# A change to a kernel

A Trainium2 kernel in raw Bass. Each change is traced through the code before it is run; then its result is given, and at the end why.

## The inputs

From the reference program:

~~~python
kernel_name = 'mk_conv_seq_d1_conv_nchw512_dae8b6'
_drawn_inputs = setup_inputs
def setup_inputs(seed: int = 0):
    np.random.seed(seed)
    _w = jnp.asarray
    def _rec_inputs():
        import jax
        import jax.numpy as jnp
        _gk = jax.random.key(seed)
        x = 7.22e-05 + 1 * jax.random.normal(jax.random.fold_in(_gk, 1), (16, 512, 32, 32), jnp.float32)
        return x
    x = _rec_inputs()
    def _L0_conv_setup():
        import jax, jax.numpy as jnp
        import numpy as np
        N_HEADS = 8
        key = jax.random.key(seed)
        k1, k2, k3 = jax.random.split(key, 3)
        B, C, H, W = (16, 512, 32, 32)
        x = jax.random.normal(k1, (B, C, H, W), dtype=jnp.float32)
        w_qkv = jax.random.normal(k2, (C, 3 * C), dtype=jnp.float32) * C ** (-0.5)
        b_qkv = jnp.zeros((3 * C,), dtype=jnp.float32)
        w_proj = jax.random.normal(k3, (C, C), dtype=jnp.float32) * C ** (-0.5)
        b_proj = jnp.zeros((C,), dtype=jnp.float32)
        return {'x': x, 'w_qkv': w_qkv, 'b_qkv': b_qkv, 'w_proj': w_proj, 'b_proj': b_proj}
    _L0_conv_all = _L0_conv_setup()
    _L0_conv_in = {k: v for k, v in _L0_conv_all.items() if k in ('w_qkv', 'b_qkv', 'w_proj', 'b_proj', )}
    del _L0_conv_all
    return {
        "x": x,
        "L0_conv_w_qkv": _L0_conv_in["w_qkv"],
        "L0_conv_b_qkv": _L0_conv_in["b_qkv"],
        "L0_conv_w_proj": _L0_conv_in["w_proj"],
        "L0_conv_b_proj": _L0_conv_in["b_proj"],
    }
def setup_inputs(seed=0):
    import zlib
    import numpy as np
    out = dict(_drawn_inputs(seed))
    spreads = {'L0_conv_b_qkv': (0.0, 0.1), 'L0_conv_b_proj': (0.0, 0.1)}
    factors = {}
    for name, (base, spread) in spreads.items():
        noise = np.random.default_rng([zlib.crc32(name.encode()), seed]).standard_normal(out[name].shape)
        drawn = base * np.exp(spread * noise) if base else spread * noise
        out[name] = jnp.asarray(drawn.astype(out[name].dtype))
    for name, factor in factors.items():
        out[name] = (out[name] * factor).astype(out[name].dtype)
    return out
~~~

## The kernel

This version passes the check below. Parts that the changes do not touch are left out, as marked.

~~~python
import concourse.bass as bass
from concourse import mybir
from contextlib import ExitStack
def attention_kernel(nc, x, w_qkv, b_qkv, w_proj, b_proj, out):
    f32, f32r = mybir.dt.float32, mybir.dt.float32r
    ACT = mybir.ActivationFunctionType
    ALU = mybir.AluOpType
    AXX = mybir.AxisListType.X
    P = 128
    BATCH, C, S = x.shape
    HEADS = 8
    D = C // HEADS
    SCALE = float(D) ** -0.5
    KT = C // P
    NH = 2
    HALF = S // NH
    IT = S // P
    UNITS = HEADS * IT
    HALVES = HEADS * NH
    RING = 3
    CHUNKS = KT * NH
    MOVES = 5
    TERMS = [(k, i, j) for k in range(KT) for i, j in ((0, 0), (0, 1), (1, 0))]
    NT = len(TERMS)
    GROUP = {0: ("v", 3), 6: ("out", -8), 8: ("out", -7), 14: ("out", -6), 16: ("out", -5),
# ... lines 26 to 28 left out
    for head in range(HEADS):
        for n in range(NH):
            GROUP[8 * head + 2 + 2 * n] = ("qk", 2 * (head + 2) + n)
    PER_BATCH = {"qk": 16, "v": 8, "out": 8}
    QK0, V0, MAX0 = 4, 3, 6
    V_HEADS = [0, 1, 2, 3, 6, 7, 4, 5]
    V_SLOT = [2, 3, 4, 5, 2, 3, 0, 1]
    V_FROM = (2, 0)
    X_SPLIT = {44 + c: c for c in range(CHUNKS)}
    X_LOAD = {40: (0, 1, 2)} | {42 + c: (c,) for c in range(RING, CHUNKS)}
    X_SLOT = [sum(c % RING == i for c in range(CHUNKS)) for i in range(RING)]
    OS_SPLIT = {1: (0, 0), 2: (0, 1), 3: (0, 2), 4: (0, 3), 18: (1, 0), 19: (1, 1), 20: (1, 2), 21: (1, 3)}
    RES_LOAD = {3: (0, 1), 11: (2,), 12: (3,), 35: (4,), 36: (5,), 43: (6,), 44: (7,)}
    OUT_STORE = {8: 0, 10: 1, 16: 2, 18: 3, 40: 4, 42: 5, 48: 6, 50: 7}
    W_PARTS = 5
    def x_chunk(b, c):
        k, n = c % KT, c // KT
        return x[b, k * P:(k + 1) * P, n * HALF:(n + 1) * HALF]
    def tile_of(t, b, g):
        n, m = g // KT, g % KT
        return t[b, m * P:(m + 1) * P, n * HALF:(n + 1) * HALF]
    def cols(n):
        return slice(n * HALF, (n + 1) * HALF)
    class Body:
        def __init__(self, b, first=False, final=False, drain=False):
            self.b, self.first, self.drain = b, first, drain
            self.before, self.now, self.ahead = not first, not drain, not final and not drain
        def on(self, i, per):
            return self.before if i < 0 else self.now if i < per else self.ahead
        def at(self, per, i):
            if isinstance(self.b, int):
                return per * self.b + i if per * self.b + i > 0 else None
            assert per + i > 0
            return per * self.b + i
        def slot(self, unit, e):
            sums = (unit + 2) // 4
            return 2 * unit + e + (max(1, sums) if self.first and unit >= 0 else sums)
        def sum_slot(self, half):
            return 0 if self.drain else self.slot(4 * half + 5, 1) + 1
# ... lines 68 to 71 left out
                    return kind, i, e
            return None, 0, 0
    SLOTS = 2 * UNITS + HALVES
    def bodies(engine, body):
        body(Body(0, first=True))
        with engine.Fori(1, BATCH - 1) as b:
            body(Body(b))
        body(Body(BATCH - 1, final=True))
        body(Body(BATCH, drain=True))
    ctx = ExitStack()
    with ctx:
        def sb(name, shape, dt=f32):
            return ctx.enter_context(nc.sbuf_tensor(name, shape, dt))
        def sem(name):
            return ctx.enter_context(nc.semaphore(name))
        def dram(name, shape):
            return nc.dram_tensor(name, shape, f32, kind="Internal").ap()
        wq_d = dram("wq_d", [HEADS, P, 2, KT, P])
        wv_d = dram("wv_d", [2, P, 2, KT, 4 * D])
# ... lines 91 to 95 left out
        wp = [sb(f"wp_{s}", [P, KT, C], f32r) for s in "hl"]
        xs = [sb(f"x_{s}", [P, KT, S], f32r) for s in "hl"]
        v_hl = sb("v_hl", [P, IT, 6, P], f32r)
# ... lines 99 to 110 left out
        ring = [sb(f"ring{i}", [P, HALF]) for i in range(RING)]
        stage = [sb(f"stage{i}", [P, HALF]) for i in range(2)]
        tmp = sb("tmp", [P, NH, HALF])
        rinv = sb("rinv", [P, NH, HALF])
# ... lines 115 to 121 left out
        bqk = sb("bqk", [P, HEADS])
        bv = sb("bv", [P, KT])
        bp = sb("bp", [P, KT])
        W = 3 * C
        o_flat = o[:].rearrange("p a b -> p (a b)")
        os_flat = os_hl[:].rearrange("p i a b -> p (i a b)")
        p_hl_flat = p_hl[:].rearrange("p i a b -> p (i a b)")
        w_stage = [o_flat[:, k % 2 * W:(k % 2 + 1) * W].rearrange("p (h c) -> p h c", h=HEADS) for k in range(KT)]
        w_split = [(os_flat, p_hl_flat)[k % 2] for k in range(KT)]
        wp_stage = o_flat[:, 0:KT * C].rearrange("p (k n) -> p k n", k=KT)
        x_stage = [p[:, c, :] for c in range(4)] + [t[:] for t in ring] + [o_flat[:, 2 * W:2 * W + HALF]]
        X_FIRST = [k + n * KT for k in range(KT) for n in range(NH)]
        st = [ctx.enter_context(nc.psum_tensor(f"st{i}", [P, HALF], f32)) for i in range(RING)]
        s1 = ctx.enter_context(nc.psum_tensor("s1", [P, S], f32))
        ps_o = ctx.enter_context(nc.psum_tensor("ps_o", [P, HALF], f32))
        acc = ctx.enter_context(nc.psum_tensor("acc", [P, HALF], f32))
        ps_g = ctx.enter_context(nc.psum_tensor("ps_g", [P, HALF], f32))
        qk_banks = [ps_o, acc, st[0], st[1]]
        v_banks = [ps_g, st[2], ps_o]
        const_loaded = sem("const_loaded")
        x_staged = [sem(f"x_staged{c}") for c in range(CHUNKS)]
        w_loaded = [sem(f"w_loaded{k}") for k in range(KT)]
        wp_loaded = sem("wp_loaded")
        w_high = sem("w_high")
        w_low = sem("w_low")
        w_stored = [sem(f"w_stored{i}") for i in range(2)]
        ready = sem("ready")
        bias_done = sem("bias_done")
        wq_loaded = [sem(f"wq_loaded{i}") for i in range(2)]
        wv_loaded = sem("wv_loaded")
        x_loaded = [sem(f"x_loaded{i}") for i in range(RING)]
        x_high = sem("x_high")
        x_low = sem("x_low")
        qk_done = sem("qk_done")
        h_done = sem("h_done")
        l_done = sem("l_done")
        moved = [sem(f"moved{i}") for i in range(2)]
        q2_filled = [sem(f"q2_filled{i}") for i in range(NH)]
        s1_done = sem("s1_done")
# ... lines 161 to 178 left out
        v_done = sem("v_done")
        vh_done = sem("vh_done")
# ... lines 181 to 185 left out
        res_loaded = [sem(f"res_loaded{i}") for i in range(2)]
        stored = [sem(f"stored{i}") for i in range(2)]
        def w_parts(k):
            qk = [w_split[k][:, s * HEADS * P:(s + 1) * HEADS * P].rearrange("p (h c) -> p h c", h=HEADS)
                  for s in range(2)]
            v = [w_split[k][:, 2 * HEADS * P + s * C:2 * HEADS * P + (s + 1) * C].rearrange("p (h d) -> p h d", h=HEADS)
                 for s in range(2)]
            return [([t[:, :, 0:D] for t in qk], w_stage[k][:, :, 0:D], SCALE),
                    ([t[:, :, D:P] for t in qk], w_stage[k][:, :, D:P], 1.0)] + [
                    ([t[:, to:to + count, :] for t in v],
                     w_stage[k][:, V_HEADS[to]:V_HEADS[to] + count, P:P + D], 1.0)
                    for to, count in ((0, 4), (4, 2), (6, 2))]
        def v_place(i):
            half, pair = i // 4 % 2, i % 4
            return v_hl[:, 2 * pair:2 * pair + 2, V_FROM[half]:V_FROM[half] + 4, :]
        def half_rows(half):
            at = half // 2 % 2 * D
            return slice(at, at + D), slice(D - at, P - at)
        block = ctx.enter_context(nc.Block())
        @block.sync
        def _(sp):
            def move_head(head):
                i = head % 2
                for dst, src in ((k1[i][0:D, :], qk_h[D:P, :]), (q1[i][0:D, :], qk_h[0:D, :]),
                                 (k1[i][D:P, :], qk_h[D:P, :]), (q1[i][D:P, :], qk_l[0:D, :]),
                                 (k2[i][D:P, :], qk_l[D:P, :])):
                    sp.dma_start(dst.bitcast(f32), src.bitcast(f32)).then_inc(moved[i], 16)
            def fill_q2(head, n):
                sp.dma_start(q2[D:P, cols(n)].bitcast(f32), q1[head % 2][0:D, cols(n)].bitcast(f32)
                             ).then_inc(q2_filled[n], 16)
            def store_max(n):
                sp.dma_start(max_d[n].rearrange("(p t) -> p t", p=P), nm[:, 4 * n:4 * n + 4].bitcast(f32)
                             ).then_inc(max_stored[n], 16)
            def load_max(n):
                sp.dma_start(q2[0:1, cols(n)].bitcast(f32), max_d[n:n + 1, :]).then_inc(max_loaded[n], 16)
            def load_wq(head):
                sp.dma_start(wq[head % 2][:].bitcast(f32), wq_d[head % HEADS]).then_inc(wq_loaded[head % 2], 16)
            def load_wv(half):
                sp.dma_start(wv[:].bitcast(f32), wv_d[half]).then_inc(wv_loaded, 16)
            def store_w(k):
                for s in range(2):
                    qk = w_split[k][:, s * HEADS * P:(s + 1) * HEADS * P].rearrange("p (h c) -> p h c", h=HEADS)
                    v = w_split[k][:, 2 * HEADS * P + s * C:2 * HEADS * P + (s + 1) * C]
                    sp.dma_start(wq_d[:, :, s, k, :].rearrange("h p c -> p h c"), qk.bitcast(f32)
                                 ).then_inc(w_stored[k % 2], 16)
                    sp.dma_start(wv_d[:, :, s, k, :].rearrange("a p c -> p a c"),
                                 v.rearrange("p (a c) -> p a c", a=2).bitcast(f32)).then_inc(w_stored[k % 2], 16)
            for i in range(2):
                sp.sem_inc(stored[i], 16)
            sp.sem_inc(st_done, 1)
            sp.sem_inc(st_free, 1)
            for k in range(KT):
                if k >= 2:
                    sp.wait_ge(w_low, W_PARTS * (k - 1))
                sp.dma_start(w_stage[k], w_qkv[k * P:(k + 1) * P, :].rearrange("p (h c) -> p h c", h=HEADS)
                             ).then_inc(w_loaded[k], 16)
                for c in (k, k + KT):
                    sp.dma_start(x_stage[c], x_chunk(0, c)).then_inc(x_staged[c], 16)
                if k >= 2:
                    store_w(k - 2)
            bq = b_qkv.rearrange("(h c) -> c h", c=3 * D)
            sp.dma_start(bqk[:], bq[0:P, :], allow_slow_non_contiguous=True).then_inc(const_loaded, 16)
            bvv = b_qkv.rearrange("(k a c) -> a c k", a=2, c=3 * D)
            for a in range(2):
                sp.dma_start(bv[a * D:(a + 1) * D, :], bvv[a, 2 * D:3 * D, :],
                             allow_slow_non_contiguous=True).then_inc(const_loaded, 16)
            sp.dma_start(bp[:], b_proj.rearrange("(m c) -> c m", c=P),
                         allow_slow_non_contiguous=True).then_inc(const_loaded, 16)
            for k in (2, 3):
                sp.wait_ge(w_low, W_PARTS * (k + 1))
                store_w(k)
            sp.dma_start(wp_stage, w_proj.rearrange("(k p) n -> p k n", p=P)).then_inc(wp_loaded, 16)
            for i in range(2):
                sp.wait_ge(w_stored[i], 16 * 4 * 2)
            load_wq(0)
            load_wq(1)
            load_wv(0)
            sp.wait_ge(l_done, 2)
            move_head(0)
            sp.wait_ge(qk_done, 2)
            load_wq(2)
            sp.wait_ge(moved[0], 16 * MOVES)
            fill_q2(0, 0)
            sp.wait_ge(max_done, 4)
            store_max(0)
            sp.wait_ge(max_stored[0], 16)
            load_max(0)
            def body(B):
                b, at = B.b, B.at
                for U in range(UNITS):
# ... lines 276 to 323 left out
                    if U == 36 and B.ahead:
                        sp.wait_ge(v_done, at(8, 8))
                        load_wv(0)
                    for c in X_LOAD.get(U, ()) if B.ahead else ():
                        sp.wait_ge(x_low, at(CHUNKS, CHUNKS + max(0, c - RING + 1)))
                        sp.dma_start(ring[c % RING][:], x_chunk(b + 1, c)).then_inc(x_loaded[c % RING], 16)
                    for g in RES_LOAD.get(U, ()) if B.before else ():
                        sp.wait_ge(stored[g % 2], at(16 * KT, 16 * (g // 2) + 16 - 16 * KT))
                        sp.dma_start(stage[g % 2][:], tile_of(x, b - 1, g)).then_inc(res_loaded[g % 2], 16)
                    if U in OUT_STORE and B.before:
                        g = OUT_STORE[U]
                        sp.wait_ge(out_ready, at(8, g + 1 - 8))
                        sp.dma_start(tile_of(out, b - 1, g), stage[g % 2][:]).then_inc(stored[g % 2], 16)
            bodies(sp, body)
            for i in range(2):
                sp.wait_ge(stored[i], 16 * KT * BATCH + 16)
        @block.tensor
        def _(pe):
            def product(bank, left, right, terms):
                for e in terms:
                    k, i, j = TERMS[e]
                    mm = nc.tensor.matmul(bank[:], left(i, k), right(j, k), start=e == 0, stop=e == NT - 1)
                return mm
            def project_qk(bank, head, n, terms):
                return product(bank, lambda i, k: wq[head % 2][:, i, k, :],
                               lambda j, k: xs[j][:, k, cols(n)], terms)
            def project_out(bank, g, terms):
                m = g % KT
                return product(bank, lambda i, k: wp[i][:, k, m * P:(m + 1) * P],
                               lambda j, k: os_hl[:, j, k, :], terms)
            def project_v(bank, pair, tile):
                for e in range(NT):
                    k, i, j = TERMS[e]
                    at = (2 * pair + tile) * P
                    mm = nc.tensor.matmul(bank[:, tile * 4 * D:(tile + 1) * 4 * D], xs[j][:, k, at:at + P],
                                          wv[:, i, k, :], start=e == 0, stop=e == NT - 1)
                return mm
            def first_scores(head, it):
                for n in range(NH):
                    mm = nc.tensor.matmul(s1[:, cols(n)], q1[head % 2][:, it // 4 * HALF + it % 4:(it // 4 + 1) * HALF:4],
                                          k1[head % 2][:, cols(n)], start=True, stop=True)
                return mm
            pe.wait_ge(x_low, CHUNKS)
            for i in range(QK0):
                if i % 2 == 0:
                    pe.wait_ge(wq_loaded[i // 2], 16)
                project_qk(qk_banks[i], i // 2, i % 2, range(NT)).then_inc(qk_done, 1)
            pe.wait_ge(wp_loaded, 16)
            pe.wait_ge(const_loaded, 16 * 4)
            for m in range(KT):
                for k in range(KT):
                    mm = nc.tensor.matmul(s1[:, m:m + 1], wp_stage[:, k, m * P:(m + 1) * P], bv[:, k:k + 1],
                                          start=k == 0, stop=k == KT - 1)
            mm.then_inc(s1_done, 1)
            pe.wait_ge(wv_loaded, 16)
            for i in range(V0):
                if i == 2:
                    pe.wait_ge(l_done, 1)
                project_v(v_banks[i], i, 0)
                project_v(v_banks[i], i, 1).then_inc(v_done, 1)
            pe.wait_ge(moved[0], 16 * MOVES)
            pe.wait_ge(bias_done, 2)
            for it in range(MAX0):
                if it:
                    pe.wait_ge(max_done, it)
                first_scores(0, it).then_inc(s1_done, 1)
            pe.wait_ge(l_done, QK0)
            pe.wait_ge(vl_done, V0)
            pe.wait_ge(ready, 1)
            def body(B):
                b, at = B.b, B.at
                held = None if B.first else ("out", -9) if B.drain else ("v", 2)
                for U in range(UNITS):
# ... lines 397 to 419 left out
                    if kind and e == 0 and held:
                        if held[0] == "qk":
                            pe.wait_ge(l_done, at(16, held[1] + 1))
                        elif held[0] == "v":
                            pe.wait_ge(vl_done, at(8, held[1] + 1))
# ... lines 425 to 427 left out
                    if kind == "qk":
                        head, n = divmod(i, 2)
                        if e == 0:
                            pe.wait_ge(wq_loaded[head % 2], at(16 * HEADS // 2, 16 * (head // 2 + 1)))
                            if head == HEADS:
                                pe.wait_ge(x_low, at(CHUNKS, CHUNKS + KT * (n + 1)))
                        mm = project_qk(ps_g, head, n, part)
                        if e == 1:
                            mm.then_inc(qk_done, 1)
                    elif kind == "v":
                        if e == 0 and i % 4 == 0:
                            pe.wait_ge(wv_loaded, at(16 * 2, 16 * (i // 4 + 1)))
                        mm = project_v(ps_g, i % 4, e)
                        if e == 1:
                            mm.then_inc(v_done, 1)
                    elif kind == "out":
                        if e == 0 and i % 4 == 0:
# ... lines 445 to 457 left out
                    if B.on(unit := U - 1, UNITS):
# ... lines 459 to 463 left out
                        for e in range(2):
                            slot = unit % 2 * 2 + e
                            values = v_hl[:, 2 * pair + e, V_SLOT[head], :]
                            pe.wait_ge(pl_done, at(2 * UNITS, 2 * unit + e + 1))
                            nc.tensor.matmul(ps_o[:], values, p_h[:, slot, :],
                                             start=pair == 0 and e == 0, stop=False)
                            mm = nc.tensor.matmul(ps_o[:], values, p_l[:, slot, :],
                                                  start=False, stop=pair == 3 and e == 1)
                        mm.then_inc(pv_done, 1)
            bodies(pe, body)
        @block.scalar
        def _(act):
            def qk_high(head, n, bank):
                nc.scalar.activation(qk_h[:, cols(n)], bank[:], ACT.Identity,
                                     bias=bqk[:, head % HEADS:head % HEADS + 1], scale=1.0).then_inc(h_done, 1)
            def v_high(i, bank):
                nc.scalar.activation(v_place(i)[:, :, :, 0:D], bank[:].rearrange("p (j a d) -> p j a d", j=2, a=4),
                                     ACT.Copy).then_inc(vh_done, 1)
            def split_x(c, src):
                nc.scalar.activation(xs[0][:, c % KT, cols(c // KT)], src, ACT.Copy).then_inc(x_high, 1)
            for k in range(KT):
                act.wait_ge(w_loaded[k], 16)
                if k >= 2:
                    act.wait_ge(w_stored[k % 2], 16 * 4)
                for dst, src, scale in w_parts(k):
                    nc.scalar.activation(dst[0], src, ACT.Copy, scale=scale).then_inc(w_high, 1)
                for c in (k, k + KT):
                    act.wait_ge(x_staged[c], 16)
                    split_x(c, x_stage[c])
            act.wait_ge(wp_loaded, 16)
            for i in range(2):
                nc.scalar.activation(wp[0][:, 2 * i:2 * i + 2, :], wp_stage[:, 2 * i:2 * i + 2, :],
                                     ACT.Copy).then_inc(w_high, 1)
            act.wait_ge(bias_done, 1)
            for i in range(QK0):
                if i == 2:
                    for j in range(V0):
                        act.wait_ge(v_done, j + 1)
                        v_high(j, v_banks[j])
                    act.wait_ge(moved[0], 16 * MOVES)
                act.wait_ge(qk_done, i + 1)
                qk_high(i // 2, i % 2, qk_banks[i])
            def body(B):
                b, at = B.b, B.at
                for U in range(UNITS):
                    h, u = divmod(U, IT)
                    if U % 4 == 1 and B.on(half := (U - 5) // 4, HALVES):
                        rows, other = half_rows(half)
                        act.wait_ge(pv_done, at(UNITS, 4 * half + 4))
                        if (v := at(8, 2 * (half // 4) + half % 2 - 1)) is not None:
                            act.wait_ge(norm_done, v)
                        nc.scalar.copy(tmp[rows, half % 2, :], ps_o[other, :]).then_inc(half_moved, 1)
                    if B.now:
                        for e in range(2):
                            slot, to = B.slot(U, e), U % 2 * 2 + e
                            act.wait_ge(st_done, at(SLOTS, slot + 1))
                            if (v := at(2 * UNITS, 2 * (U - 2) + e + 1)) is not None:
                                act.wait_ge(acc_done, v)
                                act.wait_ge(pl_done, v)
                            nc.scalar.activation(p[:, to, :], st[slot % RING][:], ACT.Exp)
                            if e == 0 and (v := at(UNITS, U - 1)) is not None:
                                act.wait_ge(pv_done, v)
                            nc.scalar.activation(p_h[:, to, :], st[slot % RING][:], ACT.Exp).then_inc(st_free, 1)
                    kind, i, e = B.group(U)
                    if kind == "qk" and e == 1:
                        head, n = divmod(i, 2)
                        act.wait_ge(qk_done, at(16, i + 1))
                        if n == 0:
                            act.wait_ge(moved[(head - 1) % 2],
                                        at(16 * MOVES * HEADS // 2, 16 * MOVES * ((head - 1) // 2 + 1)))
                        qk_high(head, n, ps_g)
                    if kind == "v" and e == 1:
                        act.wait_ge(v_done, at(8, i + 1))
                        if (v := at(UNITS, (-16, 16, 48)[i // 4])) is not None:
                            act.wait_ge(pv_done, v)
                        v_high(i, ps_g)
                    if U % 4 == 0 and B.on(half := (U - 4) // 4, HALVES):
                        act.wait_ge(acc_done, at(2 * UNITS, 8 * half + 8))
                        nc.scalar.copy(acc_h[:], acc[:]).then_inc(acch_done, 1)
                    if U % 4 == 1 and B.on(half := (U - 5) // 4, HALVES):
                        slot, n = B.sum_slot(half), half % 2
                        if (v := at(16 * HEADS, 16 * (half // 2))) is not None:
                            act.wait_ge(row_stored[n], v)
                        act.wait_ge(st_done, at(SLOTS, slot + 1))
                        nc.scalar.copy(sum_row[32 * n:32 * n + 1, :], st[slot % RING][32 * n:32 * n + 1, :]
                                       ).then_inc(st_free, 1)
                    if U in X_SPLIT and B.ahead:
                        c = X_SPLIT[U]
                        i = c % RING
                        act.wait_ge(x_loaded[i], at(16 * X_SLOT[i], 16 * (c // RING + 1)))
                        act.wait_ge(qk_done, at(16, 15 + c // KT))
                        split_x(c, ring[i][:])
                    if U in OS_SPLIT and B.before:
                        n, k = OS_SPLIT[U]
                        act.wait_ge(norm_done, at(8, 2 * k + n + 1 - 8))
                        if (n, k) == (1, 0):
                            act.wait_ge(prod_done, at(8, KT - 8))
                        nc.scalar.copy(os_h[:, k, :], o[:, k, cols(n)]).then_inc(osh_done, 1)
            bodies(act, body)
        @block.vector
        def _(dve):
            def qk_low(head, n, bank):
                nc.vector.scalar_tensor_tensor(out=qk_l[:, cols(n)], in0=bank[:],
                                               scalar=bqk[:, head % HEADS:head % HEADS + 1],
                                               in1=qk_h[:, cols(n)].bitcast(f32),
                                               op0=ALU.add, op1=ALU.subtract).then_inc(l_done, 1)
            def v_low(i, bank):
                v = v_place(i)
                nc.vector.tensor_tensor(v[:, :, :, D:P], bank[:].rearrange("p (j a d) -> p j a d", j=2, a=4),
                                        v[:, :, :, 0:D].bitcast(f32), ALU.subtract).then_inc(vl_done, 1)
            def add_probs(B, unit, e):
                probs = p[:, unit % 2 * 2 + e, :]
                dve.wait_ge(st_free, B.at(SLOTS, B.slot(unit, e) + 1))
                if unit % 4 == 0 and e == 0:
                    if (v := B.at(HALVES, unit // 4)) is not None:
                        dve.wait_ge(accl_done, v)
                    nc.vector.tensor_copy(acc[:], probs).then_inc(acc_done, 1)
                else:
                    dve.wait_ge(acc_done, B.at(2 * UNITS, 2 * unit + e))
                    nc.vector.tensor_tensor(acc[:], acc[:], probs, ALU.add).then_inc(acc_done, 1)
            def maximum(it):
                nc.vector.tensor_reduce(nm[:, it:it + 1], s1[:], AXX, ALU.max, negate=True).then_inc(max_done, 1)
            nc.vector.memset(ones[:].bitcast(f32), 1.0)
            nc.vector.memset(q2[0:D, :].bitcast(f32), 0.0)
            for i in range(2):
                nc.vector.memset(k2[i][0:D, :].bitcast(f32), 0.0)
            for k in range(KT):
                for part, (dst, src, scale) in enumerate(w_parts(k)):
                    dve.wait_ge(w_high, W_PARTS * k + part + 1)
                    nc.vector.scalar_tensor_tensor(out=dst[1], in0=src, scalar=scale, in1=dst[0].bitcast(f32),
                                                   op0=ALU.mult, op1=ALU.subtract).then_inc(w_low, 1)
            for i in range(2):
                nc.vector.memset(k2[i][0:1, :].bitcast(f32), 1.0).then_inc(ready, 1)
            dve.wait_ge(const_loaded, 16 * 4)
            nc.vector.tensor_scalar(bqk[0:D, :], bqk[0:D, :], SCALE, None, ALU.mult).then_inc(bias_done, 1)
            for i in range(2):
                dve.wait_ge(w_high, W_PARTS * KT + i + 1)
                nc.vector.tensor_tensor(wp[1][:, 2 * i:2 * i + 2, :], wp_stage[:, 2 * i:2 * i + 2, :],
                                        wp[0][:, 2 * i:2 * i + 2, :].bitcast(f32), ALU.subtract).then_inc(w_low, 1)
            dve.wait_ge(bias_done, 1)
            dve.wait_ge(s1_done, 1)
            nc.vector.tensor_tensor(bp[:], s1[:, 0:KT], bp[:], ALU.add).then_inc(bias_done, 1)
            for i in range(QK0):
                if i == 2:
                    for j in range(V0):
                        dve.wait_ge(vh_done, j + 1)
                        v_low(j, v_banks[j])
                dve.wait_ge(h_done, i + 1)
                qk_low(i // 2, i % 2, qk_banks[i])
            for it in range(MAX0):
                dve.wait_ge(s1_done, it + 2)
                maximum(it)
            def body(B):
                b, at = B.b, B.at
                for U in range(UNITS):
                    h, u = divmod(U, IT)
                    if U % 4 == 1 and B.on(half := (U - 5) // 4, HALVES):
                        rows, _ = half_rows(half)
                        dve.wait_ge(acch_done, at(HALVES, half + 1))
                        nc.vector.tensor_tensor(acc_l[:], acc[:], acc_h[:].bitcast(f32), ALU.subtract
                                                ).then_inc(accl_done, 1)
                        dve.wait_ge(half_moved, at(HALVES, half + 1))
                        nc.vector.tensor_tensor(tmp[rows, half % 2, :], ps_o[rows, :], tmp[rows, half % 2, :],
                                                ALU.add).then_inc(half_done, 1)
                    if B.on(unit := U - 1, UNITS):
                        add_probs(B, unit, 0)
                    if B.on(event := U + MAX0, UNITS):
                        head, it = divmod(event, IT)
                        if it % 4 == 0 and (v := at(16 * HEADS, 16 * head)) is not None:
                            dve.wait_ge(max_stored[it // 4], v)
                        dve.wait_ge(s1_done, at(UNITS, event + 2))
                        maximum(it)
                    if B.on(unit := U - 1, UNITS):
                        add_probs(B, unit, 1)
                    if U % 4 == 0 and B.on(half := (U - 8) // 4, HALVES):
                        n = half % 2
                        dve.wait_ge(s64_loaded[n], at(16 * HEADS, 16 * (half // 2 + 1)))
                        nc.vector.reciprocal(r64[n][:], s64[n][:]).then_inc(recip_done, 1)
                    kind, i, e = B.group(U)
                    if kind == "qk" and e == 1:
                        dve.wait_ge(h_done, at(16, i + 1))
                        qk_low(i // 2, i % 2, ps_g)
                    if kind == "v" and e == 1:
                        dve.wait_ge(vh_done, at(8, i + 1))
                        v_low(i, ps_g)
                    if kind == "out" and e == 1:
                        g = i + 8
                        dve.wait_ge(prod_done, at(8, i + 1))
                        dve.wait_ge(res_loaded[g % 2], at(16 * KT, 16 * (g // 2 + 1) - 16 * KT))
                        nc.vector.scalar_tensor_tensor(out=stage[g % 2][:], in0=ps_g[:],
                                                       scalar=bp[:, g % KT:g % KT + 1], in1=stage[g % 2][:],
                                                       op0=ALU.add, op1=ALU.add).then_inc(out_ready, 1)
            bodies(dve, body)
        @block.gpsimd
        def _(pool):
            def split_x(c, src):
                k, n = c % KT, c // KT
                nc.gpsimd.tensor_tensor(xs[1][:, k, cols(n)], src, xs[0][:, k, cols(n)].bitcast(f32),
                                        ALU.subtract).then_inc(x_low, 1)
            for i, c in enumerate(X_FIRST):
                pool.wait_ge(x_high, i + 1)
                split_x(c, x_stage[c])
            def body(B):
                b, at = B.b, B.at
                for U in range(UNITS):
                    if B.now:
                        for e in range(2):
                            to = U % 2 * 2 + e
                            pool.wait_ge(st_free, at(SLOTS, B.slot(U, e) + 1))
                            if e == 0 and (v := at(UNITS, U - 1)) is not None:
                                pool.wait_ge(pv_done, v)
                            nc.gpsimd.tensor_tensor(p_l[:, to, :], p[:, to, :], p_h[:, to, :].bitcast(f32),
                                                    ALU.subtract).then_inc(pl_done, 1)
                    if U % 16 in (3, 7) and B.on(pair := (U - 19) // 16, KT):
                        n = U % 16 // 4
                        pool.wait_ge(half_done, at(HALVES, 4 * pair + 2 + n + 1))
                        for odd in range(2):
                            pool.wait_ge(rinv_loaded[2 * odd + n], at(16 * KT, 16 * (pair + 1)))
                        nc.gpsimd.tensor_tensor(o[:, pair % KT, cols(n)], tmp[:, n, :], rinv[:, n, :],
                                                ALU.mult).then_inc(norm_done, 1)
                    if U in X_SPLIT and B.ahead:
                        c = X_SPLIT[U]
                        pool.wait_ge(x_high, at(CHUNKS, CHUNKS + c + 1))
                        split_x(c, ring[c % RING][:])
                    if U in OS_SPLIT and B.before:
                        n, k = OS_SPLIT[U]
                        pool.wait_ge(osh_done, at(8, 4 * n + k + 1 - 8))
                        nc.gpsimd.tensor_tensor(os_l[:, k, :], o[:, k, cols(n)], os_h[:, k, :].bitcast(f32),
                                                ALU.subtract).then_inc(osl_done, 1)
            bodies(pool, body)
def kernel(x, L0_conv_w_qkv, L0_conv_b_qkv, L0_conv_w_proj, L0_conv_b_proj):
    import numpy as np
    import concourse.bacc as bacc
    from concourse.bass_utils import run_bass_kernel_spmd
    x = np.asarray(x)
    batch, channels, height, width = x.shape
    arrays = {
        "x_in": np.ascontiguousarray(x).reshape(batch, channels, height * width),
        "w_qkv_in": np.ascontiguousarray(L0_conv_w_qkv),
        "b_qkv_in": np.ascontiguousarray(L0_conv_b_qkv),
        "w_proj_in": np.ascontiguousarray(L0_conv_w_proj),
        "b_proj_in": np.ascontiguousarray(L0_conv_b_proj),
    }
    nc = bacc.Bacc("TRN2", target_bir_lowering=False, num_devices=1)
    ins = [nc.dram_tensor(n, a.shape, mybir.dt.from_np(a.dtype), kind="ExternalInput").ap()
           for n, a in arrays.items()]
    out = nc.dram_tensor("out", arrays["x_in"].shape, mybir.dt.float32, kind="ExternalOutput").ap()
    attention_kernel(nc, *ins, out)
    result = run_bass_kernel_spmd(nc, [arrays], core_ids=[0])
    return result.results[0]["out"].reshape(x.shape)
~~~

## The check

Each version is built for the chip and then run in the instruction-level simulator with its race detector on. The run must end, and the outputs must be finite and agree with the reference within bounds. A version can fail by a data race, a semaphore race, a deadlock, NaN or inf, wrong values, a read of memory that it has not written, or a refusal by the build. The simulator fills memory that was never written with NaN and refuses most reads of bytes that still belong to an earlier tile.

## Change 1, to the kernel above

~~~diff
--- before.py
+++ after.py
@@ -56,10 +56,7 @@
         def on(self, i, per):
             return self.before if i < 0 else self.now if i < per else self.ahead
         def at(self, per, i):
-            if isinstance(self.b, int):
-                return per * self.b + i if per * self.b + i > 0 else None
-            assert per + i > 0
-            return per * self.b + i
+            return per * self.b + i if per * self.b + i > 0 else None
         def slot(self, unit, e):
             sums = (unit + 2) // 4
             return 2 * unit + e + (max(1, sums) if self.first and unit >= 0 else sums)
@@ -72,12 +69,9 @@
                     return kind, i, e
             return None, 0, 0
     SLOTS = 2 * UNITS + HALVES
-    def bodies(engine, body):
-        body(Body(0, first=True))
-        with engine.Fori(1, BATCH - 1) as b:
-            body(Body(b))
-        body(Body(BATCH - 1, final=True))
-        body(Body(BATCH, drain=True))
+    def bodies(body):
+        for b in range(BATCH + 1):
+            body(Body(b, first=b == 0, final=b == BATCH - 1, drain=b == BATCH))
     ctx = ExitStack()
     with ctx:
         def sb(name, shape, dt=f32):
@@ -126,10 +120,19 @@
         o_flat = o[:].rearrange("p a b -> p (a b)")
         os_flat = os_hl[:].rearrange("p i a b -> p (i a b)")
         p_hl_flat = p_hl[:].rearrange("p i a b -> p (i a b)")
-        w_stage = [o_flat[:, k % 2 * W:(k % 2 + 1) * W].rearrange("p (h c) -> p h c", h=HEADS) for k in range(KT)]
-        w_split = [(os_flat, p_hl_flat)[k % 2] for k in range(KT)]
-        wp_stage = o_flat[:, 0:KT * C].rearrange("p (k n) -> p k n", k=KT)
-        x_stage = [p[:, c, :] for c in range(4)] + [t[:] for t in ring] + [o_flat[:, 2 * W:2 * W + HALF]]
+        p_flat = p[:].rearrange("p a b -> p (a b)")
+        v_flat = v_hl[:].rearrange("p j s c -> p (j s c)")
+        wp_flat = [t[:].rearrange("p k c -> p (k c)") for t in wp]
+        w_stage = [t.rearrange("p (h c) -> p h c", h=HEADS)
+                   for t in (o_flat[:, 0:W], o_flat[:, W:2 * W], p_flat[:, 0:W], o_flat[:, 0:W])]
+        QKW = 2 * HEADS * P
+        w_split = [(os_flat[:, 0:QKW], os_flat[:, QKW:2 * W]), (p_hl_flat[:, 0:QKW], p_hl_flat[:, QKW:2 * W]),
+                   (wp_flat[0], wp_flat[1][:, 0:2 * C]), (v_flat[:, 0:QKW], v_flat[:, QKW:2 * W])]
+        qk_split = [t.rearrange("p (s h c) -> p s h c", s=2, h=HEADS) for t, _ in w_split]
+        v_split = [t.rearrange("p (s h d) -> p s h d", s=2, h=HEADS) for _, t in w_split]
+        wp_stage = o_flat[:, W:W + KT * C].rearrange("p (k n) -> p k n", k=KT)
+        x_stage = [t[:] for t in ring] + [tmp[:, n, :] for n in range(NH)] + [rinv[:, n, :] for n in range(NH)] + [
+            p_flat[:, W:W + HALF]]
         X_FIRST = [k + n * KT for k in range(KT) for n in range(NH)]
         st = [ctx.enter_context(nc.psum_tensor(f"st{i}", [P, HALF], f32)) for i in range(RING)]
         s1 = ctx.enter_context(nc.psum_tensor("s1", [P, S], f32))
@@ -144,8 +147,9 @@
         wp_loaded = sem("wp_loaded")
         w_high = sem("w_high")
         w_low = sem("w_low")
-        w_stored = [sem(f"w_stored{i}") for i in range(2)]
+        w_stored = [sem(f"w_stored{k}") for k in range(KT)]
         ready = sem("ready")
+        bias_summed = sem("bias_summed")
         bias_done = sem("bias_done")
         wq_loaded = [sem(f"wq_loaded{i}") for i in range(2)]
         wv_loaded = sem("wv_loaded")
@@ -186,10 +190,7 @@
         res_loaded = [sem(f"res_loaded{i}") for i in range(2)]
         stored = [sem(f"stored{i}") for i in range(2)]
         def w_parts(k):
-            qk = [w_split[k][:, s * HEADS * P:(s + 1) * HEADS * P].rearrange("p (h c) -> p h c", h=HEADS)
-                  for s in range(2)]
-            v = [w_split[k][:, 2 * HEADS * P + s * C:2 * HEADS * P + (s + 1) * C].rearrange("p (h d) -> p h d", h=HEADS)
-                 for s in range(2)]
+            qk, v = [qk_split[k][:, s] for s in range(2)], [v_split[k][:, s] for s in range(2)]
             return [([t[:, :, 0:D] for t in qk], w_stage[k][:, :, 0:D], SCALE),
                     ([t[:, :, D:P] for t in qk], w_stage[k][:, :, D:P], 1.0)] + [
                     ([t[:, to:to + count, :] for t in v],
@@ -224,25 +225,22 @@
                 sp.dma_start(wv[:].bitcast(f32), wv_d[half]).then_inc(wv_loaded, 16)
             def store_w(k):
                 for s in range(2):
-                    qk = w_split[k][:, s * HEADS * P:(s + 1) * HEADS * P].rearrange("p (h c) -> p h c", h=HEADS)
-                    v = w_split[k][:, 2 * HEADS * P + s * C:2 * HEADS * P + (s + 1) * C]
-                    sp.dma_start(wq_d[:, :, s, k, :].rearrange("h p c -> p h c"), qk.bitcast(f32)
-                                 ).then_inc(w_stored[k % 2], 16)
-                    sp.dma_start(wv_d[:, :, s, k, :].rearrange("a p c -> p a c"),
-                                 v.rearrange("p (a c) -> p a c", a=2).bitcast(f32)).then_inc(w_stored[k % 2], 16)
+                    sp.dma_start(wq_d[:, :, s, k, :].rearrange("h p c -> p h c"), qk_split[k][:, s].bitcast(f32)
+                                 ).then_inc(w_stored[k], 16)
+                    sp.dma_start(wv_d[:, :, s, k, :].rearrange("a p (h d) -> p a h d", h=4),
+                                 v_split[k][:, s].rearrange("p (a h) d -> p a h d", a=2).bitcast(f32)
+                                 ).then_inc(w_stored[k], 16)
             for i in range(2):
                 sp.sem_inc(stored[i], 16)
             sp.sem_inc(st_done, 1)
             sp.sem_inc(st_free, 1)
             for k in range(KT):
-                if k >= 2:
-                    sp.wait_ge(w_low, W_PARTS * (k - 1))
+                if k == 3:
+                    sp.wait_ge(w_low, W_PARTS)
                 sp.dma_start(w_stage[k], w_qkv[k * P:(k + 1) * P, :].rearrange("p (h c) -> p h c", h=HEADS)
                              ).then_inc(w_loaded[k], 16)
                 for c in (k, k + KT):
                     sp.dma_start(x_stage[c], x_chunk(0, c)).then_inc(x_staged[c], 16)
-                if k >= 2:
-                    store_w(k - 2)
             bq = b_qkv.rearrange("(h c) -> c h", c=3 * D)
             sp.dma_start(bqk[:], bq[0:P, :], allow_slow_non_contiguous=True).then_inc(const_loaded, 16)
             bvv = b_qkv.rearrange("(k a c) -> a c k", a=2, c=3 * D)
@@ -251,18 +249,15 @@
                              allow_slow_non_contiguous=True).then_inc(const_loaded, 16)
             sp.dma_start(bp[:], b_proj.rearrange("(m c) -> c m", c=P),
                          allow_slow_non_contiguous=True).then_inc(const_loaded, 16)
-            for k in (2, 3):
+            for k in range(KT):
                 sp.wait_ge(w_low, W_PARTS * (k + 1))
                 store_w(k)
-            sp.dma_start(wp_stage, w_proj.rearrange("(k p) n -> p k n", p=P)).then_inc(wp_loaded, 16)
-            for i in range(2):
-                sp.wait_ge(w_stored[i], 16 * 4 * 2)
-            load_wq(0)
-            load_wq(1)
-            load_wv(0)
             sp.wait_ge(l_done, 2)
             move_head(0)
-            sp.wait_ge(qk_done, 2)
+            for k in range(KT):
+                sp.wait_ge(w_stored[k], 16 * 4)
+            load_wv(0)
+            sp.dma_start(wp_stage, w_proj.rearrange("(k p) n -> p k n", p=P)).then_inc(wp_loaded, 16)
             load_wq(2)
             sp.wait_ge(moved[0], 16 * MOVES)
             fill_q2(0, 0)
@@ -334,7 +329,7 @@
                         g = OUT_STORE[U]
                         sp.wait_ge(out_ready, at(8, g + 1 - 8))
                         sp.dma_start(tile_of(out, b - 1, g), stage[g % 2][:]).then_inc(stored[g % 2], 16)
-            bodies(sp, body)
+            bodies(body)
             for i in range(2):
                 sp.wait_ge(stored[i], 16 * KT * BATCH + 16)
         @block.tensor
@@ -363,30 +358,33 @@
                     mm = nc.tensor.matmul(s1[:, cols(n)], q1[head % 2][:, it // 4 * HALF + it % 4:(it // 4 + 1) * HALF:4],
                                           k1[head % 2][:, cols(n)], start=True, stop=True)
                 return mm
-            pe.wait_ge(x_low, CHUNKS)
-            for i in range(QK0):
-                if i % 2 == 0:
-                    pe.wait_ge(wq_loaded[i // 2], 16)
-                project_qk(qk_banks[i], i // 2, i % 2, range(NT)).then_inc(qk_done, 1)
-            pe.wait_ge(wp_loaded, 16)
-            pe.wait_ge(const_loaded, 16 * 4)
-            for m in range(KT):
-                for k in range(KT):
-                    mm = nc.tensor.matmul(s1[:, m:m + 1], wp_stage[:, k, m * P:(m + 1) * P], bv[:, k:k + 1],
-                                          start=k == 0, stop=k == KT - 1)
-            mm.then_inc(s1_done, 1)
-            pe.wait_ge(wv_loaded, 16)
-            for i in range(V0):
-                if i == 2:
-                    pe.wait_ge(l_done, 1)
-                project_v(v_banks[i], i, 0)
-                project_v(v_banks[i], i, 1).then_inc(v_done, 1)
+            for k in range(KT):
+                pe.wait_ge(x_low, NH * (k + 1))
+                pe.wait_ge(w_low, W_PARTS * k + 2)
+                for i in range(QK0):
+                    for e in range(k * NT // KT, (k + 1) * NT // KT):
+                        _, half, part = TERMS[e]
+                        mm = nc.tensor.matmul(qk_banks[i][:], qk_split[k][:, half, i // 2, :], xs[part][:, k, cols(i % 2)],
+                                              start=e == 0, stop=e == NT - 1)
+                    if k == KT - 1:
+                        mm.then_inc(qk_done, 1)
             pe.wait_ge(moved[0], 16 * MOVES)
-            pe.wait_ge(bias_done, 2)
             for it in range(MAX0):
                 if it:
                     pe.wait_ge(max_done, it)
                 first_scores(0, it).then_inc(s1_done, 1)
+                if it == 3:
+                    pe.wait_ge(wv_loaded, 16)
+                    for i in range(V0):
+                        project_v(v_banks[i], i, 0)
+                        project_v(v_banks[i], i, 1).then_inc(v_done, 1)
+                    pe.wait_ge(wp_loaded, 16)
+                    pe.wait_ge(const_loaded, 16 * 4)
+                    for m in range(KT):
+                        for k in range(KT):
+                            mm = nc.tensor.matmul(acc[:, m:m + 1], wp_stage[:, k, m * P:(m + 1) * P], bv[:, k:k + 1],
+                                                  start=k == 0, stop=k == KT - 1)
+                    mm.then_inc(bias_summed, 1)
             pe.wait_ge(l_done, QK0)
             pe.wait_ge(vl_done, V0)
             pe.wait_ge(ready, 1)
@@ -428,7 +426,7 @@
                     if kind == "qk":
                         head, n = divmod(i, 2)
                         if e == 0:
-                            pe.wait_ge(wq_loaded[head % 2], at(16 * HEADS // 2, 16 * (head // 2 + 1)))
+                            pe.wait_ge(wq_loaded[head % 2], at(16 * HEADS // 2, 16 * (head // 2)))
                             if head == HEADS:
                                 pe.wait_ge(x_low, at(CHUNKS, CHUNKS + KT * (n + 1)))
                         mm = project_qk(ps_g, head, n, part)
@@ -470,7 +468,7 @@
                             mm = nc.tensor.matmul(ps_o[:], values, p_l[:, slot, :],
                                                   start=False, stop=pair == 3 and e == 1)
                         mm.then_inc(pv_done, 1)
-            bodies(pe, body)
+            bodies(body)
         @block.scalar
         def _(act):
             def qk_high(head, n, bank):
@@ -483,26 +481,30 @@
                 nc.scalar.activation(xs[0][:, c % KT, cols(c // KT)], src, ACT.Copy).then_inc(x_high, 1)
             for k in range(KT):
                 act.wait_ge(w_loaded[k], 16)
-                if k >= 2:
-                    act.wait_ge(w_stored[k % 2], 16 * 4)
-                for dst, src, scale in w_parts(k):
+                parts = w_parts(k)
+                for dst, src, scale in parts[:2]:
                     nc.scalar.activation(dst[0], src, ACT.Copy, scale=scale).then_inc(w_high, 1)
                 for c in (k, k + KT):
                     act.wait_ge(x_staged[c], 16)
                     split_x(c, x_stage[c])
+                for dst, src, scale in parts[2:]:
+                    nc.scalar.activation(dst[0], src, ACT.Copy, scale=scale).then_inc(w_high, 1)
+            act.wait_ge(bias_done, 1)
+            for i in range(QK0):
+                if i == 2:
+                    act.wait_ge(moved[0], 16 * MOVES)
+                act.wait_ge(qk_done, i + 1)
+                qk_high(i // 2, i % 2, qk_banks[i])
+            act.wait_ge(l_done, QK0)
+            for k in range(KT):
+                act.wait_ge(w_stored[k], 16 * 4)
+            for i in range(V0):
+                act.wait_ge(v_done, i + 1)
+                v_high(i, v_banks[i])
             act.wait_ge(wp_loaded, 16)
             for i in range(2):
                 nc.scalar.activation(wp[0][:, 2 * i:2 * i + 2, :], wp_stage[:, 2 * i:2 * i + 2, :],
                                      ACT.Copy).then_inc(w_high, 1)
-            act.wait_ge(bias_done, 1)
-            for i in range(QK0):
-                if i == 2:
-                    for j in range(V0):
-                        act.wait_ge(v_done, j + 1)
-                        v_high(j, v_banks[j])
-                    act.wait_ge(moved[0], 16 * MOVES)
-                act.wait_ge(qk_done, i + 1)
-                qk_high(i // 2, i % 2, qk_banks[i])
             def body(B):
                 b, at = B.b, B.at
                 for U in range(UNITS):
@@ -559,7 +561,7 @@
                         if (n, k) == (1, 0):
                             act.wait_ge(prod_done, at(8, KT - 8))
                         nc.scalar.copy(os_h[:, k, :], o[:, k, cols(n)]).then_inc(osh_done, 1)
-            bodies(act, body)
+            bodies(body)
         @block.vector
         def _(dve):
             def qk_low(head, n, bank):
@@ -587,6 +589,8 @@
             nc.vector.memset(q2[0:D, :].bitcast(f32), 0.0)
             for i in range(2):
                 nc.vector.memset(k2[i][0:D, :].bitcast(f32), 0.0)
+            dve.wait_ge(const_loaded, 16 * 4)
+            nc.vector.tensor_scalar(bqk[0:D, :], bqk[0:D, :], SCALE, None, ALU.mult).then_inc(bias_done, 1)
             for k in range(KT):
                 for part, (dst, src, scale) in enumerate(w_parts(k)):
                     dve.wait_ge(w_high, W_PARTS * k + part + 1)
@@ -594,25 +598,28 @@
                                                    op0=ALU.mult, op1=ALU.subtract).then_inc(w_low, 1)
             for i in range(2):
                 nc.vector.memset(k2[i][0:1, :].bitcast(f32), 1.0).then_inc(ready, 1)
-            dve.wait_ge(const_loaded, 16 * 4)
-            nc.vector.tensor_scalar(bqk[0:D, :], bqk[0:D, :], SCALE, None, ALU.mult).then_inc(bias_done, 1)
+            for i in range(2):
+                dve.wait_ge(h_done, i + 1)
+                qk_low(0, i, qk_banks[i])
+            for it in range(4):
+                dve.wait_ge(s1_done, it + 1)
+                maximum(it)
+            for i in range(2):
+                dve.wait_ge(h_done, i + 3)
+                qk_low(1, i, qk_banks[i + 2])
+            for i in range(V0):
+                dve.wait_ge(vh_done, i + 1)
+                v_low(i, v_banks[i])
             for i in range(2):
                 dve.wait_ge(w_high, W_PARTS * KT + i + 1)
                 nc.vector.tensor_tensor(wp[1][:, 2 * i:2 * i + 2, :], wp_stage[:, 2 * i:2 * i + 2, :],
                                         wp[0][:, 2 * i:2 * i + 2, :].bitcast(f32), ALU.subtract).then_inc(w_low, 1)
-            dve.wait_ge(bias_done, 1)
-            dve.wait_ge(s1_done, 1)
-            nc.vector.tensor_tensor(bp[:], s1[:, 0:KT], bp[:], ALU.add).then_inc(bias_done, 1)
-            for i in range(QK0):
-                if i == 2:
-                    for j in range(V0):
-                        dve.wait_ge(vh_done, j + 1)
-                        v_low(j, v_banks[j])
-                dve.wait_ge(h_done, i + 1)
-                qk_low(i // 2, i % 2, qk_banks[i])
-            for it in range(MAX0):
-                dve.wait_ge(s1_done, it + 2)
+            dve.wait_ge(bias_summed, 1)
+            nc.vector.tensor_tensor(bp[:], acc[:, 0:KT], bp[:], ALU.add).then_inc(bias_done, 1)
+            for it in range(4, MAX0):
+                dve.wait_ge(s1_done, it + 1)
                 maximum(it)
+            dve.wait_ge(bias_done, 2)
             def body(B):
                 b, at = B.b, B.at
                 for U in range(UNITS):
@@ -631,7 +638,7 @@
                         head, it = divmod(event, IT)
                         if it % 4 == 0 and (v := at(16 * HEADS, 16 * head)) is not None:
                             dve.wait_ge(max_stored[it // 4], v)
-                        dve.wait_ge(s1_done, at(UNITS, event + 2))
+                        dve.wait_ge(s1_done, at(UNITS, event + 1))
                         maximum(it)
                     if B.on(unit := U - 1, UNITS):
                         add_probs(B, unit, 1)
@@ -653,7 +660,7 @@
                         nc.vector.scalar_tensor_tensor(out=stage[g % 2][:], in0=ps_g[:],
                                                        scalar=bp[:, g % KT:g % KT + 1], in1=stage[g % 2][:],
                                                        op0=ALU.add, op1=ALU.add).then_inc(out_ready, 1)
-            bodies(dve, body)
+            bodies(body)
         @block.gpsimd
         def _(pool):
             def split_x(c, src):
@@ -690,7 +697,7 @@
                         pool.wait_ge(osh_done, at(8, 4 * n + k + 1 - 8))
                         nc.gpsimd.tensor_tensor(os_l[:, k, :], o[:, k, cols(n)], os_h[:, k, :].bitcast(f32),
                                                 ALU.subtract).then_inc(osl_done, 1)
-            bodies(pool, body)
+            bodies(body)
 def kernel(x, L0_conv_w_qkv, L0_conv_b_qkv, L0_conv_w_proj, L0_conv_b_proj):
     import numpy as np
     import concourse.bacc as bacc
~~~

### Trace

1. Hunks in order.
   - `at`: drops the int test and the assert. `bodies`: a Python loop over 17 bodies replaces `Fori`.
   - Staging: `w_stage[2]` moves to `p_flat[:, 0:W]` and `w_stage[3]` reuses `o_flat[:, 0:W]`. `w_split` gets four homes: `os_hl`, `p_hl`, `wp`, `v_hl`. `wp_stage` shifts to `o_flat[:, W:]`. `x_stage` uses `ring`, `tmp`, `rinv` and the tail of `p`.
   - Semaphores: `w_stored` becomes one per k, and `bias_summed` is new.
   - `w_parts` and `store_w` use `qk_split` and `v_split`.
   - Sync prologue: in the load loop the wait on `w_low` is only at k == 3, stores come after the loop, and `load_wq(0)` and `load_wq(1)` go.
   - Tensor prologue: heads 0 and 1 are projected straight from `qk_split`; V and the bias product sit after score tile 3; the bias product goes to `acc`. The body's `wq_loaded` count drops by 16.
   - Scalar prologue: x splits sit between the weight parts; V highs and `wp[0]` come last.
   - Vector prologue: the `const_loaded` wait and the `bqk` scaling move ahead of the weight loop; maxima are interleaved; the `s1_done` counts drop by 1.

2. `at` and `bodies`. For b = 0 the value is i if positive, else None, as in the old int branch. For b from 1 to 15 it is 16b-style arithmetic on ints, and at b = 16 `drain` is set. `first=b == 0`, `final=b == BATCH - 1` and `drain=b == BATCH` give the same four kinds of body. All five engine calls are renamed to `bodies(body)`. The counts equal those the loop's registers held.

3. Sizes. W = 1536 and QKW = 2·8·128 = 2048.
   - `p_flat` is 4·512 = 2048 columns: 0:1536 for `w_stage[2]`, 1536:2048 for `x_stage[7]`. These are disjoint.
   - `v_hl` is 8·6·128 = 6144 columns, of which 3072 are used. `wp_flat[0]` is 2048, exactly QKW, and `wp_flat[1][:, 0:1024]` fits.
   - `wp_stage` ends at 3584. The old code already reached 2·1536 + 512 = 3584 in `o_flat`, so it fits.
   - `x_stage` has 3 + 2 + 2 + 1 = 8 entries for CHUNKS = 8.

4. Does `w_stage[3]` overwrite `w_stage[0]` too soon? Sync has `if k == 3: sp.wait_ge(w_low, W_PARTS)`, that is `w_low` >= 5. The five Vector parts of k = 0 each wait on `w_high`, so both readers of `w_stage[0]` are finished. The data is safe, provided `w_low` can reach 5 while Sync stands there. That question is taken up in step 6.

5. Sync's issue order as printed: the four `sem_inc` calls; k = 0, 1, 2, each loading `w_stage[k]` and chunks k and k+4; at k = 3 the wait for `w_low` >= 5; then the k = 3 loads. Only after the loop come `sp.dma_start(bqk[:], ...).then_inc(const_loaded, 16)`, two for `bv` and one for `bp`. Those four DMAs are the 64 counts of `const_loaded`. Nothing earlier on Sync touches `const_loaded`.

6. Vector's order after the change: memsets of `ones`, `q2` and `k2`; then `dve.wait_ge(const_loaded, 16 * 4)`; then the `bqk` scaling with `bias_done`; then the weight loop, whose `scalar_tensor_tensor` ends in `.then_inc(w_low, 1)`. Is there a cycle?
   - Vector's first `w_low` increment lies behind `const_loaded` >= 64.
   - `const_loaded` leaves 0 only when Sync issues the constant loads, behind `w_low` >= 5.
   - `w_low` is 0 at that moment. The other `w_low` increments, for `wp[1]`, are also on Vector and come later still.
   
   In the old code Vector waited for `const_loaded` only after the weight loop, so `w_low` could reach the values Sync asked for. With the moved wait, Sync stops at k = 3 with `w_low` = 0 and Vector stops with `const_loaded` = 0. Each needs the other.

7. Could another engine break it? The Scalar, Tensor and GpSimd blocks have no increment of `const_loaded` or `w_low`: GpSimd increments `x_low`, `pl_done`, `norm_done` and `osl_done`; Scalar increments `w_high`, `x_high`, `h_done`, `vh_done`, `half_moved`, `st_free`, `acch_done` and `osh_done`. Tensor lines 397-419, 425-427 and 445-457 lie in its body, and Sync lines 276-323 in Sync's body. Those come after the prologues, so they cannot run first. Lines 161-178 and 181-185 stand among semaphore declarations, and the left-out declarations earlier hold buffers. The increments in question are all printed.

8. What the other engines do meanwhile. Scalar handles k = 0, 1, 2 and then stops at `w_loaded[3]` >= 16, since that DMA is not issued. GpSimd splits chunks 0, 4, 1, 5, 2, 6 and waits for `x_high` >= 7. Tensor passes `x_low` >= 2 and stops at `pe.wait_ge(w_low, 2)`. All five engines are stopped, independent of timing.

9. Is a race met before the stall? The accesses that run are loads into distinct stages, Scalar's writes to `os_hl`, `p_hl` and `wp` and to `xs[0]`, and GpSimd's writes to `xs[1]`. Scalar waits on `w_loaded[k]` and on `x_staged[c]`; GpSimd waits on `x_high`. `x_stage[7]`, in the tail of `p`, is not loaded before the stall, and `w_stage[2]` occupies other columns of `p`. Vector's memsets touch `ones`, `q2` and `k2`, used by no one yet. No conflict appears.

10. Remaining places, briefly.
    - Tensor: k = 0 runs terms 0..2 and k = 3 runs 9..11, over four accumulations in four separate PSUM banks `ps_o`, `acc`, `st[0]`, `st[1]`. The Trainium skill warns about groups open at once in one bank and quadrant; here each group has its own bank.
    - `pe.wait_ge(w_low, W_PARTS * k + 2)` covers both qk parts, high and low.
    - `wq_loaded` for head 2 now needs 16·1, met by `load_wq(2)`, and `wq_d` is complete by the waits on all four `w_stored`.
    - The bias product in `acc`: `moved[0]` >= 80 follows `l_done` >= 2, so `qk_banks[1]` has been read. Vector's read of it is closed by `bias_done` >= 2 before the body.
    - `s1_done` without the bias count fits `it + 1` and `event + 1` in the printed lines. Whether a Sync wait among lines 276-323 counts `s1_done` is not visible.

11. Operands. The `store_w` V views are `p a h d` on both sides, 128 × 2 × 4 × 64. `acc[:, 0:KT]` is one PSUM input beside `bp` in SBUF, as the skill permits for VectorE. Nothing in the printed lines suggests a refusal for an illegal operand.

12. Weighing. The one fault found is the cycle of `const_loaded` and `w_low` between Vector and Sync. It holds on every schedule and is met in the prologue, before any output exists. Later doubts are never reached. The forecast is that the run stops in a deadlock, with Sync at the k == 3 wait and Vector at its moved `const_loaded` wait.

Verdict before the run: it deadlocks (chance of passing: 2 in 100).

### Result

The version deadlocked.

~~~text
DeadlockException: Deadlock detected!
simulate(): machine quiescent with 54 timeline(s) still parked — deadlock:
  core 0 I-31515: parked on SemWait { wait: SyncWait { sync_type: semaphore, id: 112, ant_name: Some("w_loaded3"), wait_mode: sem_ge_imm, wait_value: Some(16), wait_reg: None }, receive_overhead_ns: 8 }
  core 0 I-46487: parked on SemWait { wait: SyncWait { sync_type: semaphore, id: 100, ant_name: Some("const_loaded"), wait_mode: sem_ge_imm, wait_value: Some(64), wait_reg: None }, receive_overhead_ns: 7 }
[cut]
~~~

## Trying a fix

Step 6 found this cycle. The message's `const_loaded` wait for 64 is Vector's moved wait; its `w_loaded3` wait for 16 is Scalar's, as in step 8; the rest is cut. Vector must finish its `w_low` loop before `const_loaded`; `bqk` is needed only after `qk_done`.

~~~diff
--- before.py
+++ after.py
@@ -590,6 +590,4 @@
             for i in range(2):
                 nc.vector.memset(k2[i][0:D, :].bitcast(f32), 0.0)
-            dve.wait_ge(const_loaded, 16 * 4)
-            nc.vector.tensor_scalar(bqk[0:D, :], bqk[0:D, :], SCALE, None, ALU.mult).then_inc(bias_done, 1)
             for k in range(KT):
                 for part, (dst, src, scale) in enumerate(w_parts(k)):
@@ -599,4 +597,6 @@
             for i in range(2):
                 nc.vector.memset(k2[i][0:1, :].bitcast(f32), 1.0).then_inc(ready, 1)
+            dve.wait_ge(const_loaded, 16 * 4)
+            nc.vector.tensor_scalar(bqk[0:D, :], bqk[0:D, :], SCALE, None, ALU.mult).then_inc(bias_done, 1)
             for i in range(2):
                 dve.wait_ge(h_done, i + 1)
~~~

Vector can now raise `w_low` to 5 without `const_loaded`, so Sync passes k == 3 and issues the constants. The scaling still precedes Scalar's first `qk_high` through `bias_done`, and `h_done` orders Vector's own read of `bqk` after it. No count changes. The printed prologue waits close without another cycle. The remaining risk is a hidden fault, likely a left-out Sync wait that still counts the old bias increment of `s1_done`. Chance of passing: 87 in 100.

The patched version passed the check.

The run confirms that the two moved lines end the deadlock and that no later fault shows in the simulator; the patched version was not run on a chip. It cures the fault and gives up the early `bqk` scaling. "Vector must finish its `w_low` loop" is too strong: Sync asks for 5, the k = 0 parts. Issuing the constant loads before Sync's k == 3 wait is another place to mend. The forecast's left-out Sync wait was a guess.

## Why change 1 failed

The rule comes from the code: an engine's stream does not pass an unmet wait. Before the change, Vector's wait on the constants stood after its weight loop, so the loop's increments came first. A chip would hang too (not run): the Trainium skill's page on hangs names an unsatisfiable set of semaphore waits as a cause.

The trace in hindsight. Step 6 decided it, with step 5's order on Sync; both hold. Step 8's stop of Scalar is printed in the message.

Step 7's remark that the left-out declarations "hold buffers" was a guess about unprinted lines, and step 10 left open whether an unseen Sync wait counts `s1_done`. The patched version keeps the same `s1_done` counts and passed, which settles that second doubt for the simulator.

To carry over. When a wait is moved earlier on an engine, list the increments that it now precedes, and check whether the instruction that feeds the moved wait stands, directly or through other engines, behind a wait that cannot be met without one of them.
